# A change to a kernel

A Trainium2 kernel in Tile. Each change is traced through the code before it is run; then its result is given, and at the end why.

## The inputs

The reference program's inputs, by name, type and shape:

~~~text
x: float32 [32, 128, 128]
ctx_1024: float32 [32, 128, 128]
L0_xattn_Wq: float32 [128, 128]
L0_xattn_bq: float32 [128]
L0_xattn_Wk: float32 [128, 128]
L0_xattn_bk: float32 [128]
L0_xattn_Wv: float32 [128, 128]
L0_xattn_bv: float32 [128]
L0_xattn_Wo: float32 [128, 128]
L0_xattn_bo: float32 [128]
L0_ffn_conf_w: float32 [8, 128]
L0_ffn_conf_b: float32 [8]
L0_ffn_gate_w: float32 [8, 512, 128]
L0_ffn_up_w: float32 [8, 512, 128]
L0_ffn_down_w: float32 [8, 128, 512]
L0_ffn_wealth: float32 [8]
~~~

## The kernel

This version passes the check below.

~~~python
from contextlib import ExitStack
import concourse.bass as bass
import concourse.tile as tile
from concourse import mybir
from concourse._compat import with_exitstack
from concourse.bass import ds
from concourse.masks import make_identity
F32 = mybir.dt.float32
FR = mybir.dt.float32r
BF = mybir.dt.bfloat16
I32 = mybir.dt.int32
AF = mybir.ActivationFunctionType
ALU = mybir.AluOpType
AX = mybir.AxisListType
PSUM = bass.MemoryType.PSUM
DRAM = bass.MemoryType.DRAM
NB, P, D = 32, 128, 128
H, DH = 16, 8
E, FF = 8, 512
NC = FF // P
E, FF = 8, 512
NC = FF // P
GS = [8, 8, 8, 8]
TT = 256
CAP = NB * P + TT
PADROW = E * CAP
RW = D + E + 1
EPS = 1e-5
GU = 2 * FF
WW = GU + NC * D
NTILES = (2 * NB * P + E * (TT - 1)) // TT
class Background:
    def __init__(self):
        self.q = []
    def add(self, gen):
        self.q.append(gen)
    def step(self, n=1):
        while n and self.q:
            try:
                next(self.q[0])
                n -= 1
            except StopIteration:
                self.q.pop(0)
    def drain(self):
        while self.q:
            self.step()
@with_exitstack
def build(ctx, tc, x_d, ctxT_d, wqkv_d, wo_d, woT_d, brow_d, bo_d, borow_d, confw_d,
          confb_d, wealth_d, w_d, out):
    nc = tc.nc
    V, S, GP, PE, SP = nc.vector, nc.scalar, nc.gpsimd, nc.tensor, nc.sync
    ET = mybir.EngineType
    ctx.enter_context(tc.manual_schedule(engines={ET.PE, ET.DVE, ET.Activation, ET.SP}))
    cp = ctx.enter_context(tc.tile_pool(name="c", bufs=1))
    dp = ctx.enter_context(tc.tile_pool(name="d", bufs=1, space=DRAM))
    pp = ctx.enter_context(tc.tile_pool(name="p", bufs=8, space=PSUM))
    wp = ctx.enter_context(tc.tile_pool(name="w", bufs=2))
    def bank():
        return pp.tile([P, 512], F32, tag="ps", name="ps", bufs=8)
    def C(shape, dt, name):
        return cp.tile(shape, dt, name=name, tag=name)
    def T(shape, name, bufs=2, dt=F32, tag=None):
        return wp.tile(shape, dt, name=name, tag=tag or name, bufs=bufs)
    S.preload_act_table_set("natural_log_exp_and_others")
    XS = dp.tile([PADROW + TT, RW], F32, name="XS")
    bg = Background()
    xg, cg = {}, {}
    def load_x(b0, b1):
        t = C([P, b1 - b0, D], F32, f"x{b0}")
        SP.dma_start(t, x_d[b0:b1].rearrange("b p h -> p b h"))
        for b in range(b0, b1):
            xg[b] = t[:, b - b0, :]
    def load_c(b0, b1):
        t = T([P, 4 * P], "cT", 3)
        SP.dma_start(t[:, :(b1 - b0) * P], ctxT_d[:, b0 * P:b1 * P])
        for b in range(b0, b1):
            cg[b] = t[:, (b - b0) * P:(b - b0 + 1) * P]
    def load(name, shape, src):
        t = C(shape, F32, name)
        SP.dma_start(t, src)
        return t
    load_x(0, 2)
    wqkv = load("wqkv", [P, 3 * D], wqkv_d)
    confw = load("confw", [E, D], confw_d)
    braw = load("braw", [P, 3 * D], brow_d)
    load_c(0, 2)
    woT = load("woT", [P, D], woT_d)
    wo = C([P, D + E], F32, "wo")
    SP.dma_start(wo[:, :D], wo_d)
    boraw = C([P, D + E], F32, "boraw")
    SP.dma_start(boraw[:, :D], borow_d)
    bo = load("bo", [P, 1], bo_d)
    load_x(2, 8)
    load_c(2, 4)
    confb = load("confb", [P, E], confb_d)
    wealth = load("wealth", [P, E], wealth_d)
    ident = C([P, P], F32, "ident")
    make_identity(nc, ident)
    ones = C([P, P], BF, "ones")
    GP.memset(ones, 1.0)
    b3 = C([P, 3 * D], BF, "b3")
    GP.memset(b3, 0.0)
    brow = C([P, 3 * D + E], BF, "brow")
    GP.memset(brow, 0.0)
    GP.memset(brow[96:97, 0:256], 1.0)
    neg1 = C([P, 1], F32, "neg1")
    GP.memset(neg1, -1.0)
    bo3 = C([P, D + E], BF, "bo3")
    GP.memset(bo3, 0.0)
    tri = C([P, P], F32, "tri")
    GP.memset(tri, 1.0)
    GP.affine_select(out=tri, in_=tri, compare_op=ALU.is_ge, fill=0.0, base=0,
                     pattern=[[1, P]], channel_multiplier=-1)
    it_i = C([P, 64], I32, "it_i")
    GP.iota(it_i, pattern=[[1, 64]], base=0, channel_multiplier=0)
    ids = C([P, NB], I32, "ids")
    GP.iota(ids, pattern=[[P, NB]], base=0, channel_multiplier=1)
    def rsqrt(y, a, v):
        V.tensor_scalar(y.bitcast(I32), v.bitcast(I32), -0.5, 1597463007.0, ALU.mult, ALU.add)
        yield
        for _ in range(3):
            V.tensor_tensor(a, y, y, ALU.mult)
            yield
            V.scalar_tensor_tensor(a, a, -0.5, v, ALU.mult, ALU.mult)
            yield
            V.scalar_tensor_tensor(y, a, 1.5, y, ALU.add, ALU.mult)
            yield
    ln1 = {}
    def norm1(b0, b1, here):
        n = b1 - b0
        nm, m2, r, a = (C([P, n], F32, f"{k}{b0}") for k in ("l1nm", "l1m2", "l1r", "l1a"))
        if here:
            for i in range(n):
                bst = T([P, 6], "bst", 2)
                mv = T([P, 2], "mv", 2)
                V.bn_stats(bst, xg[b0 + i])
                V.bn_aggr(mv, bst)
                V.tensor_scalar(nm[:, i:i + 1], mv[:, 0:1], -1.0, None, ALU.mult)
                V.tensor_scalar(m2[:, i:i + 1], mv[:, 1:2], EPS, None, ALU.add)
        else:
            for i in range(n):
                S.activation(T([P, D], "junk", 2), xg[b0 + i], AF.Identity, accum_out=nm[:, i:i + 1])
                yield
            V.tensor_scalar(nm, nm, -1.0 / D, None, ALU.mult)
            yield
            for i in range(n):
                S.activation(T([P, D], "junk", 2), xg[b0 + i], AF.Square, bias=nm[:, i:i + 1],
                             accum_out=m2[:, i:i + 1])
                yield
            V.tensor_scalar(m2, m2, 1.0 / D, EPS, ALU.mult, ALU.add)
            yield
        yield from rsqrt(r, a, m2)
        V.tensor_tensor(nm, nm, r, ALU.mult)
        yield
        V.tensor_tensor(m2, m2, r, ALU.mult)
        yield
        for i in range(n):
            ln1[b0 + i] = (r[:, i:i + 1], nm[:, i:i + 1], m2[:, i:i + 1])
    for _ in norm1(0, 2, True):
        pass
    def split3(f, raw, n):
        a0 = T([P, 3 * D], "ex", 2, BF)
        a1 = T([P, 3 * D], "kv", 2, BF)
        r1 = T([P, 3 * D], "m")
        V.tensor_copy(a0[:, :n], raw)
        V.tensor_tensor(r1[:, :n], raw, a0[:, :n], ALU.subtract)
        V.tensor_copy(a1[:, :n], r1[:, :n])
        V.tensor_copy(f[0:1, :], a0[0:1, :n])
        V.tensor_copy(f[32:33, :], a1[32:33, :n])
        V.tensor_tensor(f[64:65, :], r1[64:65, :n], a1[64:65, :n], ALU.subtract)
    split3(b3, braw, 3 * D)
    V.tensor_copy(brow[0:96, 0:256], b3[0:96, 0:256])
    V.tensor_copy(brow[0:96, 264:392], b3[0:96, 256:384])
    cmean = C([E, 1], F32, "cmean")
    V.tensor_reduce(cmean, confw, AX.X, ALU.add)
    cwc = C([E, D], F32, "cwc")
    V.tensor_scalar(cmean, cmean, 1.0 / D, None, ALU.mult)
    V.tensor_scalar(cwc, confw, cmean, None, ALU.subtract)
    ps = bank()
    PE.transpose(ps[:, :E], cwc, ident[:E, :E])
    wq = C([P, D + E], F32, "wq")
    V.tensor_copy(wq[:, D:], ps[:, :E])
    V.tensor_copy(wq[:, :D], wqkv[:, 0:D])
    def late_setup():
        ps = bank()
        PE.matmul(ps[:, :E], lhsT=woT, rhs=wq[:, D:], start=True, stop=True)
        V.tensor_copy(wo[:, D:], ps[:, :E])
        borep = T([P, P], "ex")
        V.tensor_copy(borep, bo.to_broadcast([P, P]))
        ps = bank()
        PE.matmul(ps[:, :E], lhsT=borep, rhs=wq[:, D:], start=True, stop=True)
        V.tensor_copy(boraw[:, D:], ps[:, :E])
        split3(bo3, boraw, D + E)
    stri = C([P, P], BF, "stri")
    it = C([P, 64], F32, "it")
    code = C([P, E], F32, "code")
    ebase = C([P, E], F32, "ebase")
    thr = C([P, E, 16], F32, "thr")
    thr0 = C([P, E, 16], F32, "thr0")
    pad = C([P, 2, RW], F32, "pad")
    pid = C([P, 2], I32, "pid")
    zr = C([P, 2, D], F32, "zr")
    base = [C([P, E], BF, "base0")]
    done = C([P, E], F32, "done")
    def later_setup():
        GP.memset(pad, 0.0)
        GP.iota(pid, pattern=[[P, 2]], base=NB * P, channel_multiplier=1)
        GP.memset(zr, 0.0)
        GP.memset(base[0], 0.0)
        GP.memset(done, 0.0)
        SP.dma_start(out[NB * P:NB * P + TT, :].rearrange("(a p) h -> p a h", p=P), zr)
        V.tensor_tensor(stri, tri, ident, ALU.subtract)
        yield
        V.tensor_copy(it, it_i)
        yield
        V.tensor_scalar(code, it[:, :E], -1.0, float(E), ALU.mult, ALU.add)
        yield
        V.tensor_scalar(ebase, it[:, :E], float(CAP), None, ALU.mult)
        yield
        V.tensor_scalar(thr, it[:, 0:16].unsqueeze(1).to_broadcast([P, E, 16]), float(TT), float(TT),
                        ALU.mult, ALU.add)
        yield
        V.tensor_scalar(thr0, thr, float(TT), None, ALU.subtract)
        yield
        V.tensor_copy(pad[:, :, RW - 1:RW].bitcast(I32), pid.unsqueeze(2))
        pad_rows(XS[PADROW:PADROW + TT, :])
        yield
    st = {}
    grp = {}
    for g, n in enumerate(GS):
        for i in range(n):
            grp[sum(GS[:g]) + i] = (g, i)
    x1g, lgg, ssg, m2g, rtg, posg, cnt = {}, {}, {}, {}, {}, {}, {}
    def xn_act(b):
        while b not in ln1:
            bg.step()
        r, nmr, _ = ln1[b]
        xn = T([P, D], "xn")
        S.activation(xn, xg[b], AF.Identity, bias=nmr, scale=r)
        st[b] = dict(xn=xn)
    def xn_T(b):
        ps = bank()
        PE.transpose(ps[:, :P], st[b]["xn"], ident)
        xnT = T([P, P], "xnT")
        S.copy(xnT, ps[:, :P])
        st[b]["xnT"] = xnT
    def qkv(b):
        d = st[b]
        pa = bank()
        c = cg[b]
        PE.matmul(pa[:, 0:392], lhsT=ones, rhs=brow, start=True, stop=False)
        PE.matmul(pa[:, 0:128], lhsT=c, rhs=wqkv[:, D:2 * D], start=False, stop=False)
        PE.matmul(pa[:, 264:392], lhsT=c, rhs=wqkv[:, 2 * D:3 * D], start=False, stop=False)
        PE.matmul(pa[:, 128:264], lhsT=d["xnT"], rhs=wq, start=False, stop=True)
        ex = T([P, 256], "ex")
        S.activation(ex, pa[:, 0:256], AF.Exp, bias=neg1)
        vc = T([P, E + D], "vc", 6)
        S.copy(vc, pa[:, 256:392])
        kq = T([P, 256], "kq", 3)
        V.scalar_tensor_tensor(kq, ex, 1.0, pa[:, 0:256], ALU.min, ALU.max)
        kv = T([P, DH, H, DH], "kv")
        GP.tensor_tensor(
            kv, vc[:, E:].rearrange("p (h k) -> p h k", h=H).unsqueeze(1).to_broadcast([P, DH, H, DH]),
            kq[:, 0:128].rearrange("p (h d) -> p d h", h=H).unsqueeze(3).to_broadcast([P, DH, H, DH]),
            ALU.mult)
        d.update(vc=vc, kq=kq, kv=kv)
    def zsum(b):
        d = st[b]
        pz = bank()
        PE.matmul(pz[:, :P], lhsT=d["kq"][:, 128:256], rhs=tri, start=True, stop=True)
        y0 = T([P, P], "y0", 4)
        S.activation(y0, pz[:, :P], AF.Ln)
        S.activation(y0, y0, AF.Exp, scale=-1.0)
        d.update(pz=pz, y0=y0)
    def zfix(b):
        d = st[b]
        a = T([P, P], "za")
        V.scalar_tensor_tensor(a, d["pz"][:, :P], -1.0, d["y0"], ALU.mult, ALU.mult)
        d.update(za=a)
    def sums(b, i):
        d = st[b]
        kv = d["kv"].rearrange("p d h k -> p (d h k)")
        if i == 0:
            d["m"] = T([P, DH, H, DH], "m")
        m = d["m"]
        ps = bank()
        PE.matmul(ps, lhsT=tri, rhs=kv[:, 512 * i:512 * i + 512], start=True, stop=True)
        q = d["kq"][:, 128:256].rearrange("p (h d) -> p d h", d=DH)[:, 4 * i:4 * i + 4, :]
        V.tensor_tensor(m[:, 4 * i:4 * i + 4], ps.rearrange("p (d h k) -> p d h k", h=H, k=DH),
                        q.unsqueeze(3).to_broadcast([P, 4, H, DH]), ALU.mult)
    def half(b):
        m = st[b]["m"]
        V.tensor_tensor(m[:, 0:4], m[:, 0:4], m[:, 4:8], ALU.add)
    def resT(b):
        d = st[b]
        m = d["m"].rearrange("p d h k -> p d (h k)")
        ps = bank()
        for i in range(4):
            PE.matmul(ps[:, :P], lhsT=m[:, i, :], rhs=ident, start=(i == 0), stop=(i == 3))
        d["pr"] = ps
    def oT(b):
        d = st[b]
        t, o = T([P, P], "rt0"), T([P, P], "oT")
        V.tensor_tensor(t, d["pr"][:, :P], d["y0"], ALU.mult)
        V.scalar_tensor_tensor(o, d["za"], 2.0, t, ALU.add, ALU.mult)
        d["oT"] = o
    def proj(b):
        d = st[b]
        pw = bank()
        PE.matmul(pw[:, :D + E], lhsT=ones, rhs=bo3, start=True, stop=False)
        PE.matmul(pw[:, :D + E], lhsT=d["oT"], rhs=wo, start=False, stop=True)
        d["pw"] = pw
    def resid(b):
        d = st.pop(b)
        pw = d["pw"]
        g, i = grp[b]
        if i == 0:
            x1g[g] = T([P, GS[g], D], "x1")
            lgg[g] = T([P, GS[g], E], "lg")
            ssg[g] = T([P, GS[g]], "ss")
            m2g[g] = T([P, GS[g]], "m2")
        V.scalar_tensor_tensor(x1g[g][:, i, :], pw[:, :D], 1.0, xg[b], ALU.mult, ALU.add,
                               accum_out=ssg[g][:, i:i + 1])
        V.tensor_scalar(ssg[g][:, i:i + 1], ssg[g][:, i:i + 1], -1.0 / D, None, ALU.mult)
        V.scalar_tensor_tensor(lgg[g][:, i, :], d["vc"][:, :E], ln1[b][2], pw[:, D:D + E], ALU.mult, ALU.add)
        S.activation(T([P, D], "junk", 2), x1g[g][:, i, :], AF.Square, bias=ssg[g][:, i:i + 1],
                     accum_out=m2g[g][:, i:i + 1])
    def bc(ap, n):
        return ap.unsqueeze(2).to_broadcast([P, n, E])
    def eb(ap, n):
        return ap.unsqueeze(1).to_broadcast([P, n, E])
    def route(g):
        G = GS[g]
        b0 = sum(GS[:g])
        x1, lg, nm, m2 = x1g.pop(g), lgg.pop(g), ssg.pop(g), m2g.pop(g)
        q = SP.dma_start(out[b0 * P:(b0 + G) * P, :].rearrange("(b p) h -> p b h", p=P), x1)
        tc.declare_no_dep(q.ins, group="add", reason="other tokens")
        r, a = T([P, G], "l2r"), T([P, G], "l2a")
        V.tensor_scalar(m2, m2, 1.0 / D, EPS, ALU.mult, ALU.add)
        yield
        yield from rsqrt(r, a, m2)
        V.tensor_tensor(nm, nm, r, ALU.mult)
        yield
        rt = T([P, G, RW], "rt")
        GP.tensor_copy(rt[:, :, RW - 1:RW].bitcast(I32), ids[:, b0:b0 + G].unsqueeze(2))
        def t3(name, dt=F32):
            return T([P, G, E], name, 2, dt, "r_" + name)
        def t2(name, dt=F32):
            return T([P, G], name, 2, dt, "r_" + name)
        bid = t3("bid")
        V.tensor_tensor(bid, lg, bc(r, G), ALU.mult)
        yield
        V.tensor_tensor(bid, bid, eb(confb, G), ALU.add)
        yield
        S.activation(bid, bid, AF.Exp, scale=-1.0)
        yield
        hs = list(range(G))
        def h1():
            if hs:
                i = hs.pop(0)
                S.activation(rt[:, i, 0:D], x1[:, i, :], AF.Identity, bias=nm[:, i:i + 1], scale=r[:, i:i + 1])
        h1()
        V.tensor_scalar(bid, bid, 1.0, None, ALU.add)
        yield
        V.reciprocal(bid, bid)
        yield
        V.tensor_tensor(bid, bid, eb(wealth, G), ALU.mult)
        yield
        sel, top = [], []
        for k in range(2):
            m = t2(f"m{k}")
            V.tensor_reduce(m, bid, AX.X, ALU.max)
            yield
            h1()
            c = t3("cd")
            V.tensor_tensor(c, bid, bc(m, G), ALU.is_equal)
            yield
            h1()
            V.tensor_tensor(c, c, eb(code, G), ALU.mult)
            yield
            mx = t2("mx")
            V.tensor_reduce(mx, c, AX.X, ALU.max)
            yield
            h1()
            s = t3(f"s{k}")
            V.tensor_tensor(s, c, bc(mx, G), ALU.is_equal)
            yield
            sel.append(s)
            top.append(m)
            if k == 0:
                V.scalar_tensor_tensor(bid, s, -1e30, bid, ALU.mult, ALU.add)
                yield
            h1()
        w1, w2 = t2("w1"), t2("w2")
        V.tensor_tensor(w2, top[1], top[0], ALU.subtract)
        yield
        S.activation(w2, w2, AF.Exp)
        yield
        while hs:
            h1()
            yield
        sb = t3("sb", BF)
        V.tensor_tensor(sb, sel[0], sel[1], ALU.add)
        yield
        cum = T([P, G + 1, E], "cum", 2, BF)
        V.tensor_copy(cum[:, 0, :], base[g])
        yield
        for i in range(G):
            V.tensor_tensor(cum[:, i + 1, :], cum[:, i, :], sb[:, i, :], ALU.add)
            yield
        base.append(cum[:, G, :])
        ps = bank()
        PE.matmul(ps[:, 0:G * E], lhsT=stri, rhs=sb.rearrange("p g e -> p (g e)"), start=True, stop=False)
        PE.matmul(ps[:, 0:G * E], lhsT=ones, rhs=cum[:, 0:G, :].rearrange("p g e -> p (g e)"),
                  start=False, stop=True)
        PE.matmul(ps[:, G * E:G * E + E], lhsT=ones, rhs=cum[:, G, :], start=True, stop=True)
        V.tensor_scalar(w1, w2, 1.0, None, ALU.add)
        yield
        V.reciprocal(w1, w1)
        yield
        pos = t3("pos")
        V.tensor_tensor(pos, ps[:, 0:G * E].rearrange("p (g e) -> p g e", e=E), eb(ebase, G), ALU.add)
        yield
        n = T([P, E], "cnt", 2)
        V.tensor_copy(n, ps[:, G * E:G * E + E])
        yield
        V.tensor_tensor(w2, w2, w1, ALU.mult)
        yield
        u1, u2, p1, p2 = t3("u1"), t3("u2"), t3("p1"), t3("p2")
        V.tensor_tensor(p1, pos, sel[0], ALU.mult)
        yield
        V.tensor_tensor(p2, pos, sel[1], ALU.mult)
        yield
        V.tensor_tensor(u1, sel[0], bc(w1, G), ALU.mult)
        yield
        V.tensor_tensor(u2, sel[1], bc(w2, G), ALU.mult)
        yield
        pf = T([P, 2, G], "pf")
        posi = T([P, 2, G], "posi", 2, I32)
        V.tensor_reduce(pf[:, 0, :], p1, AX.X, ALU.add)
        yield
        V.tensor_reduce(pf[:, 1, :], p2, AX.X, ALU.add)
        yield
        V.tensor_tensor(rt[:, :, D:D + E], u1, u2, ALU.add)
        yield
        V.tensor_copy(posi, pf)
        yield
        cnt[g], rtg[g], posg[g] = n, rt, posi
    def scatter(b):
        g, i = grp[b]
        for k in range(2):
            q = GP.indirect_dma_start(
                out=XS[:, :], out_offset=bass.IndirectOffsetOnAxis(ap=posg[g][:, k, i:i + 1], axis=0),
                in_=rtg[g][:, i, :], in_offset=None)
            tc.declare_no_dep(q.ins, group="xs", reason="every row is written once")
            tc.declare_no_dep(q.ins, group="ld", reason="rows of later tiles")
            tc.add_to_no_dep_group("xs", q.ins)
    def pad_rows(dst):
        q = SP.dma_start(dst.rearrange("(a p) r -> p a r", p=P), pad)
        tc.declare_no_dep(q.ins, group="xs", reason="rows behind an expert's last")
        tc.declare_no_dep(q.ins, group="ld", reason="rows behind an expert's last")
        tc.add_to_no_dep_group("xs", q.ins)
    plan = {}
    def assign(g, N, last):
        n = cnt[g]
        def t1(name, w=E, dt=F32):
            return T([P, w], name, 1, dt, "a_" + name)
        if last:
            rp = t1("rp")
            V.tensor_tensor(rp, n, ebase, ALU.add)
            yield
            rpi = t1("rpi", E, I32)
            V.tensor_copy(rpi, rp)
            yield
            for e in range(E):
                rv = SP.value_load(rpi[0:1, e:e + 1], min_val=0, max_val=PADROW)
                pad_rows(XS[ds(rv, TT), :])
        cmp_ = T([P, E, 16], "cmp", 1)
        V.tensor_tensor(cmp_, n.unsqueeze(2).to_broadcast([P, E, 16]), thr0 if last else thr,
                        ALU.is_gt if last else ALU.is_ge)
        yield
        av = t1("av")
        V.tensor_reduce(av, cmp_, AX.X, ALU.add)
        yield
        V.tensor_tensor(av, av, done, ALU.subtract)
        yield
        cum = av
        for sh in (1, 2, 4):
            c2 = t1(f"cum{sh}")
            V.tensor_tensor(c2[:, sh:], cum[:, sh:], cum[:, :E - sh], ALU.add)
            V.tensor_copy(c2[:, :sh], cum[:, :sh])
            yield
            cum = c2
        oh = T([P, N, E], f"oh{g}", 1)
        le = T([P, N, E], f"le{g}", 1)
        V.tensor_tensor(le, eb(cum, N), bc(it[:, :N], N), ALU.is_le)
        yield
        bse = t1("bse")
        V.tensor_tensor(bse, done, av, ALU.add)
        yield
        V.tensor_scalar(oh[:, :, 0:1], le[:, :, 0:1], -1.0, 1.0, ALU.mult, ALU.add)
        V.tensor_tensor(oh[:, :, 1:], le[:, :, :E - 1], le[:, :, 1:], ALU.subtract)
        yield
        V.tensor_tensor(bse, bse, cum, ALU.subtract)
        yield
        e_f = t1("ef", N)
        V.tensor_reduce(e_f, le, AX.X, ALU.add)
        yield
        V.scalar_tensor_tensor(bse, bse, float(TT), ebase, ALU.mult, ALU.add)
        yield
        V.tensor_tensor(le, oh, eb(bse, N), ALU.mult)
        yield
        row = t1("row", N)
        V.tensor_reduce(row, le, AX.X, ALU.add)
        yield
        V.scalar_tensor_tensor(row, it[:, :N], float(TT), row, ALU.mult, ALU.add)
        yield
        reg = T([P, 2, N], f"reg{g}", 1, I32)
        if last:
            inv = t1("inv", N)
            V.tensor_scalar(inv, e_f, float(E), float(PADROW), ALU.is_equal, ALU.mult)
            yield
            V.tensor_tensor(row, row, inv, ALU.add)
            yield
            V.tensor_scalar(row, row, float(PADROW), None, ALU.min)
            V.tensor_scalar(e_f, e_f, float(E - 1), None, ALU.min)
            yield
        else:
            al = t1("al")
            V.tensor_reduce(al, oh.rearrange("p t e -> p e t"), AX.X, ALU.add)
            yield
            V.tensor_tensor(done, done, al, ALU.add)
            yield
        V.tensor_scalar(reg[:, 1, :], e_f, float(WW), None, ALU.mult)
        V.tensor_copy(reg[:, 0, :], row)
        yield
        plan[g] = (reg, oh)
    tiles = {}
    def t_load(t, reg, oh, i):
        rv = SP.value_load(reg[0:1, 0, i:i + 1], min_val=0, max_val=PADROW)
        ev = SP.value_load(reg[0:1, 1, i:i + 1], min_val=0, max_val=(E - 1) * WW)
        wt = T([P, WW], "wt", 3)
        SP.dma_start(wt, w_d[:, ds(ev, WW)])
        xs = T([P, 2, RW], "xs", 4)
        q = SP.dma_start(xs, XS[ds(rv, TT), :].rearrange("(a p) r -> p a r", p=P))
        tc.add_to_no_dep_group("ld", q.ins)
        tiles[t] = dict(wt=wt, xs=xs, oh=oh[:, i, :])
    def t_in(t):
        z = tiles[t]
        xs, wt = z["xs"], z["wt"]
        ps = bank()
        for a in range(2):
            PE.transpose(ps[:, a * P:(a + 1) * P], xs[:, a, 0:D], ident)
        xh, xl = T([P, TT], "xh", 2, FR), T([P, TT], "xl", 2, FR)
        S.copy(xh, ps[:, :TT])
        V.tensor_tensor(xl, ps[:, :TT], xh.bitcast(F32), ALU.subtract)
        z.update(xh=xh, xl=xl, wh=T([P, GU], "wh", 2, FR), wl=T([P, GU], "wl", 2, FR),
                 hT=T([P, NC, TT], "hT"))
    def t_split(t, i):
        z = tiles[t]
        o = slice(512 * i, 512 * i + 512)
        S.copy(z["wh"][:, o], z["wt"][:, o])
        V.tensor_tensor(z["wl"][:, o], z["wt"][:, o], z["wh"][:, o].bitcast(F32), ALU.subtract)
    def t_weight(t):
        z = tiles[t]
        wm, w = T([P, 2, E], "wm"), T([P, 2], "wsel", 3)
        V.tensor_tensor(wm, z["xs"][:, :, D:D + E], z["oh"].unsqueeze(1).to_broadcast([P, 2, E]), ALU.mult)
        V.tensor_reduce(w, wm, AX.X, ALU.add)
        z["w"] = w
    def t_gu(t, c):
        z = tiles[t]
        ps = bank()
        for j in range(2):
            o = ps[:, j * TT:(j + 1) * TT]
            s = slice(256 * c + P * j, 256 * c + P * j + P)
            PE.matmul(o, lhsT=z["wh"][:, s], rhs=z["xh"], start=True, stop=False)
            PE.matmul(o, lhsT=z["wh"][:, s], rhs=z["xl"], start=False, stop=False)
            PE.matmul(o, lhsT=z["wl"][:, s], rhs=z["xh"], start=False, stop=True)
        sg = T([P, TT], "sg", 3)
        S.activation(sg, ps[:, 0:TT], AF.Silu)
        V.tensor_tensor(z["hT"][:, c, :], sg, ps[:, TT:2 * TT], ALU.mult)
    def t_down(t, c):
        z = tiles[t]
        if c == 0:
            z["py"] = bank()
        for a in range(2):
            PE.matmul(z["py"][:, a * P:(a + 1) * P], lhsT=z["hT"][:, c, a * P:(a + 1) * P],
                      rhs=z["wt"][:, GU + c * D:GU + (c + 1) * D],
                      start=(c == 0 and a == 0), stop=(c == NC - 1), skip_group_check=True)
    def t_out(t):
        z = tiles.pop(t)
        y = T([P, 2, D], "y", 3)
        for a in range(2):
            S.activation(y[:, a, :], z["py"][:, a * P:(a + 1) * P], AF.Copy, scale=z["w"][:, a:a + 1])
        for a in range(2):
            q = GP.indirect_dma_start(
                out=out, out_offset=bass.IndirectOffsetOnAxis(ap=z["xs"][:, a, RW - 1:RW].bitcast(I32), axis=0),
                in_=y[:, a, :], in_offset=None, compute_op=ALU.add)
            tc.declare_no_dep(q.ins, group=f"add{t}", reason="other tokens")
            tc.add_to_no_dep_group(f"add{t}", q.ins)
            tc.add_to_no_dep_group("add", q.ins)
    load_c(4, 8)
    load_x(8, 16)
    L1 = [(2, 8), (8, 16), (16, 24), (24, 32)]
    ready = []
    xn_act(0)
    xn_T(0)
    NS1 = sum(GS[:-1]) - 7
    for m in range(NB + 4):
        def live(k):
            return 0 <= m - k < NB
        if m == 0:
            for _ in norm1(2, 8, True):
                pass
            bg.add(later_setup())
        if m + 1 < NB:
            xn_act(m + 1)
        if live(4):
            resid(m - 4)
            g, i = grp[m - 4]
            if i == GS[g] - 1:
                bg.add(route(g))
                def then(g=g):
                    ready.extend(b for b in grp if grp[b][0] == g)
                    if g == len(GS) - 2:
                        yield from assign(g, NS1, False)
                    yield
                bg.add(then())
        bg.step(1)
        if live(3):
            oT(m - 3)
        bg.step(1)
        if live(0):
            qkv(m)
        bg.step(2)
        if m == 0:
            late_setup()
        if live(1):
            sums(m - 1, 0)
            bg.step(2)
            sums(m - 1, 1)
            bg.step(1)
            half(m - 1)
        bg.step(2)
        if live(2):
            resT(m - 2)
        if live(1):
            zsum(m - 1)
        bg.step(1)
        if m + 1 < NB:
            xn_T(m + 1)
        if live(3):
            proj(m - 3)
        bg.step(1)
        if live(1):
            zfix(m - 1)
        bg.step(1)
        if m in (1, 4, 17):
            b0 = {1: 8, 4: 16, 17: 24}[m]
            bg.add(norm1(b0, b0 + 8, False))
            if b0 + 16 <= NB:
                load_x(b0 + 8, b0 + 16)
        if m % 4 == 1 and m + 7 + 4 <= NB:
            load_c(m + 7, m + 11)
        if ready:
            scatter(ready.pop(0))
    g1, g2 = len(GS) - 2, len(GS) - 1
    def tail():
        while ready:
            scatter(ready.pop(0))
            yield
        yield from assign(g2, NTILES - NS1, True)
    bg.add(tail())
    while g1 not in plan:
        bg.step()
    def ld(t):
        if t >= NTILES:
            return
        g, i = (g1, t) if t < NS1 else (g2, t - NS1)
        while g not in plan:
            bg.step()
        t_load(t, *plan[g], i)
    ld(0)
    ld(1)
    t_in(0)
    t_split(0, 0)
    t_split(0, 1)
    t_weight(0)
    for t in range(NTILES):
        ld(t + 2)
        n = t + 1 < NTILES
        t_gu(t, 0)
        bg.step(4)
        if t > 0:
            t_down(t - 1, 3)
            t_out(t - 1)
        if n:
            t_split(t + 1, 0) if t + 1 in tiles and "wh" in tiles[t + 1] else None
        t_gu(t, 1)
        bg.step(4)
        t_down(t, 0)
        if n:
            t_in(t + 1)
            t_split(t + 1, 0)
        t_gu(t, 2)
        bg.step(4)
        t_down(t, 1)
        if n:
            t_split(t + 1, 1)
            t_weight(t + 1)
        t_gu(t, 3)
        bg.step(4)
        t_down(t, 2)
    t_down(NTILES - 1, 3)
    t_out(NTILES - 1)
def layout(a):
    import numpy as np
    A = np.ascontiguousarray
    f = "L0_ffn_"
    t = "L0_xattn_"
    rep = lambda v: A(np.broadcast_to(v, (P, v.shape[-1])))
    return dict(
        x=a["x"],
        ctxT=A(a["ctx_1024"].reshape(NB * P, D).T),
        wqkv=A(np.concatenate([a[t + "Wq"], a[t + "Wk"], a[t + "Wv"]], 1)),
        wo=a[t + "Wo"],
        woT=A(a[t + "Wo"].T),
        brow=rep(np.concatenate([a[t + "bk"], a[t + "bq"], a[t + "bv"]])),
        bo=A(a[t + "bo"].reshape(D, 1)),
        borow=rep(a[t + "bo"]),
        confw=a[f + "conf_w"],
        confb=rep(a[f + "conf_b"]),
        wealth=rep(a[f + "wealth"]),
        w=A(np.concatenate([
            np.stack([a[f + "gate_w"].reshape(E, NC, P, D), a[f + "up_w"].reshape(E, NC, P, D)], 2)
            .transpose(4, 0, 1, 2, 3).reshape(D, E, GU),
            a[f + "down_w"].transpose(0, 2, 1).reshape(E, NC, P, D).transpose(2, 0, 1, 3).reshape(P, E, NC * D),
        ], 2).reshape(P, E * WW)),
    )
def kernel(**inputs):
    import numpy as np
    import concourse.bacc as bacc
    from concourse.bass_utils import run_bass_kernel_spmd
    arrays = layout({k: np.asarray(v) for k, v in inputs.items()})
    nc = bacc.Bacc("TRN2", target_bir_lowering=False, num_devices=1)
    ins, args = {}, []
    for n, v in arrays.items():
        ins[f"in_{n}_dram"] = np.ascontiguousarray(v)
        args.append(nc.dram_tensor(f"in_{n}_dram", v.shape, mybir.dt.from_np(v.dtype), kind="ExternalInput").ap())
    out = nc.dram_tensor("out_0_dram", (NB * P + TT, D), F32, kind="ExternalOutput").ap()
    with tile.TileContext(nc) as tc:
        build(tc, *args, out)
    r = run_bass_kernel_spmd(nc, [ins], core_ids=[0])
    return r.results[0]["out_0_dram"][:NB * P].reshape(NB, P, D)
~~~

## The check

Each version is built for the chip and then run in the instruction-level simulator with its race detector on. The run must end, and the outputs must be finite and agree with the reference within bounds. A version can fail by a data race, a semaphore race, a deadlock, NaN or inf, wrong values, a read of memory that it has not written, or a refusal by the build. The simulator fills memory that was never written with NaN and refuses most reads of bytes that still belong to an earlier tile. Tile gives a tile its slot at its first write; tiles of one tag take their slots in the order in which the code first writes them, while other ready work may be reordered; a deadlock over slots is found when the kernel is built.

## Change 1, to the kernel above

~~~diff
--- before.py
+++ after.py
@@ -50,7 +50,7 @@
     nc = tc.nc
     V, S, GP, PE, SP = nc.vector, nc.scalar, nc.gpsimd, nc.tensor, nc.sync
     ET = mybir.EngineType
-    ctx.enter_context(tc.manual_schedule(engines={ET.PE, ET.DVE, ET.Activation, ET.SP}))
+    ctx.enter_context(tc.manual_schedule(engines={ET.PE, ET.DVE, ET.Activation, ET.Pool, ET.SP}))
     cp = ctx.enter_context(tc.tile_pool(name="c", bufs=1))
     dp = ctx.enter_context(tc.tile_pool(name="d", bufs=1, space=DRAM))
     pp = ctx.enter_context(tc.tile_pool(name="p", bufs=8, space=PSUM))
@@ -259,10 +259,12 @@
         kq = T([P, 256], "kq", 3)
         V.scalar_tensor_tensor(kq, ex, 1.0, pa[:, 0:256], ALU.min, ALU.max)
         kv = T([P, DH, H, DH], "kv")
-        GP.tensor_tensor(
-            kv, vc[:, E:].rearrange("p (h k) -> p h k", h=H).unsqueeze(1).to_broadcast([P, DH, H, DH]),
-            kq[:, 0:128].rearrange("p (h d) -> p d h", h=H).unsqueeze(3).to_broadcast([P, DH, H, DH]),
-            ALU.mult)
+        vb = vc[:, E:].rearrange("p (h k) -> p h k", h=H).unsqueeze(1).to_broadcast([P, 4, H, DH])
+        kb = kq[:, 0:128].rearrange("p (h d) -> p d h", h=H)
+        for i in range(2):
+            GP.tensor_tensor(kv[:, 4 * i:4 * i + 4], vb,
+                             kb[:, 4 * i:4 * i + 4].unsqueeze(3).to_broadcast([P, 4, H, DH]), ALU.mult)
+            scatter_next()
         d.update(vc=vc, kq=kq, kv=kv)
     def zsum(b):
         d = st[b]
@@ -446,15 +448,20 @@
         V.tensor_copy(posi, pf)
         yield
         cnt[g], rtg[g], posg[g] = n, rt, posi
-    def scatter(b):
+    def scatter(b, k):
         g, i = grp[b]
-        for k in range(2):
-            q = GP.indirect_dma_start(
-                out=XS[:, :], out_offset=bass.IndirectOffsetOnAxis(ap=posg[g][:, k, i:i + 1], axis=0),
-                in_=rtg[g][:, i, :], in_offset=None)
-            tc.declare_no_dep(q.ins, group="xs", reason="every row is written once")
-            tc.declare_no_dep(q.ins, group="ld", reason="rows of later tiles")
-            tc.add_to_no_dep_group("xs", q.ins)
+        q = GP.indirect_dma_start(
+            out=XS[:, :], out_offset=bass.IndirectOffsetOnAxis(ap=posg[g][:, k, i:i + 1], axis=0),
+            in_=rtg[g][:, i, :], in_offset=None)
+        tc.declare_no_dep(q.ins, group="xs", reason="every row is written once")
+        tc.declare_no_dep(q.ins, group="ld", reason="rows of later tiles")
+        tc.add_to_no_dep_group("xs", q.ins)
+    def scatter_next():
+        if ready:
+            scatter(*ready.pop(0))
+    def apart():
+        GP.memset(T([P, 1], "apart", 1), 0.0)
+    ready = []
     def pad_rows(dst):
         q = SP.dma_start(dst.rearrange("(a p) r -> p a r", p=P), pad)
         tc.declare_no_dep(q.ins, group="xs", reason="rows behind an expert's last")
@@ -593,6 +600,8 @@
         for a in range(2):
             S.activation(y[:, a, :], z["py"][:, a * P:(a + 1) * P], AF.Copy, scale=z["w"][:, a:a + 1])
         for a in range(2):
+            if a:
+                apart()
             q = GP.indirect_dma_start(
                 out=out, out_offset=bass.IndirectOffsetOnAxis(ap=z["xs"][:, a, RW - 1:RW].bitcast(I32), axis=0),
                 in_=y[:, a, :], in_offset=None, compute_op=ALU.add)
@@ -602,7 +611,6 @@
     load_c(4, 8)
     load_x(8, 16)
     L1 = [(2, 8), (8, 16), (16, 24), (24, 32)]
-    ready = []
     xn_act(0)
     xn_T(0)
     NS1 = sum(GS[:-1]) - 7
@@ -621,7 +629,7 @@
             if i == GS[g] - 1:
                 bg.add(route(g))
                 def then(g=g):
-                    ready.extend(b for b in grp if grp[b][0] == g)
+                    ready.extend((b, k) for b in grp if grp[b][0] == g for k in range(2))
                     if g == len(GS) - 2:
                         yield from assign(g, NS1, False)
                     yield
@@ -662,12 +670,11 @@
                 load_x(b0 + 8, b0 + 16)
         if m % 4 == 1 and m + 7 + 4 <= NB:
             load_c(m + 7, m + 11)
-        if ready:
-            scatter(ready.pop(0))
     g1, g2 = len(GS) - 2, len(GS) - 1
     def tail():
         while ready:
-            scatter(ready.pop(0))
+            scatter_next()
+            apart()
             yield
         yield from assign(g2, NTILES - NS1, True)
     bg.add(tail())
~~~

### Trace

1. The hunks, in order.
   - `manual_schedule` gains `ET.Pool`, so Pool instructions keep code order.
   - `qkv`: the single Pool product into `kv` becomes two halves, `kv[:, 4*i:4*i+4]`, each followed by `scatter_next()`.
   - `scatter(b, k)` now issues one indirect DMA. It reads `posg[g]` (tag `posi`, bufs 2) and `rtg[g]` (tag `rt`, bufs 2) and writes `XS`.
   - `scatter_next`, `apart` (tag `apart`, [P,1], bufs 1) and an earlier `ready = []` are new.
   - `t_out`: an `apart()` stands between the two accumulating scatters. The later `ready = []` goes.
   - `then`: `ready` receives (b, k) pairs, 16 per group.
   - The main loop loses its scatter at the end of each trip. `tail` does one scatter plus `apart()` per yield.

2. Halves of `kv`. The tile is [P, 8, 16, 8]. Trip i=0 writes d 0..3 and i=1 writes d 4..7. `vb` is [P,4,16,8] with a zero step on d. `kb[:, 4i:4i+4].unsqueeze(3)` is [P,4,16,1] broadcast to [P,4,16,8], so the shapes match. All operands are SBUF, which suits GpSimd (it has no PSUM access). `sums(b, i)` reads columns 512*i to 512*i+511, which are d 4i..4i+3. Every byte is written, and the products are the old ones.

3. Names. `ready` is a local of `build`, set before the first `qkv(0)`. `ready.extend` and `pop` mutate that one list, and deleting the second assignment leaves a single binding. `scatter(*ready.pop(0))` unpacks (b, k). At `qkv(0)` the list is empty, so nothing is issued. Closed.

4. `apart`. A memset of a one-buffer tile, with no reader. Each new tile follows the release of the previous one, whose only accessor is an earlier Pool memset. Growth is one small padded slot. It closes at `GP.memset(T([P, 1], "apart", 1), 0.0)`.

5. Does code order on Pool meet a slot wait that only a later Pool instruction can satisfy? The candidates are `rt` and `posi`, two slots each, read by the scatters. `route(g)` first writes `rt` through `GP.tensor_copy(rt[:, :, RW - 1:RW]...)`. For g=2 this needs group 0's scatters finished, and for g=3 group 1's. When each scatter is written in the code must therefore be counted.

6. Steps per trip m: 1 + 1 + 2, then 2 + 1 inside `live(1)`, then 2 + 1 + 1 + 1. That is 12 with `live(1)` and 9 without. `StopIteration` does not consume a step.

7. Yields of `route`, G=8:
   - m2 1, rsqrt 1+3*3=10, nm 1: 12. The `rt` copy runs in step 13, just before `bid`'s yield.
   - bid through wealth, 6 more: 18.
   - k=0 has 6 and k=1 has 5: 29.
   - w2 and its exp: 31. `h1` has been called 9 times, so `hs` is empty and its loop adds none.
   - sb 32, first cum 33, eight cum adds 41.
   - w1, reciprocal, pos, n, w2: 46. p1, p2, u1, u2: 50. pf twice, rt, posi: 54.

   The 55th step enters `then` and runs `ready.extend`. `norm1(..., False)` has 8+1+8+1+10+1+1 = 30 yields.

8. Group 0. `route(0)` is added at m=11, with the earlier norms finished. Trips 11..14 give 48 steps, and the 55th is the seventh step of m=15, after `qkv(15)`. The 16 entries go two per `qkv`, at m=16..23. `route(2)` is added at m=27, and its `rt` copy is step 13, in m=28. Group 0 is finished by then, so this pair closes.

9. Group 1. `norm1(24, 32)` is added at the end of m=17 and takes 12 steps of m=18, 12 of m=19 and 6 of m=20. `route(1)`, added at m=19, waits behind it: 6 steps in m=20 and 48 in m=21..24, making 54. The 55th is the first step of m=25, before `qkv(25)`. `qkv` is guarded by `live(0)`, so it runs only to m=31. Trips m=25..31 are seven calls, 14 scatters, covering blocks 8..14. Entries (15, 0) and (15, 1) remain.

10. Could anything issue those two during m=32..35? The lines `if ready: scatter(ready.pop(0))` at trip end are gone, and `scatter_next` is called only in `qkv` and `tail`. So no. Before the change, the trip-end scatter handled blocks 8..15 at m=25..32, including trips without `qkv`. That timing agrees with the passing version. The count is also not delicate: to finish group 1, its entries would have to be ready before `qkv(24)`, about nine steps earlier.

11. When is `rt` of group 3 written? `route(2)` takes 48 steps in m=27..30 and reaches `then` at the seventh step of m=31. `assign(2)` has 18 yields and `then` one more: 6 in m=31, 12 in m=32, 1 in m=33. The queue is then empty. `resid(31)` at m=35 adds `route(3)`, which receives 9 steps. After the loop `tail()` is added behind `route(3)` and `then(3)`. Plan 2 already exists, so `while g1 not in plan` does nothing. In tile t=0 the first `bg.step(4)` brings steps 10..13, and step 13 writes the Pool `tensor_copy` into `rt` of group 3. `tail` starts only after step 55, so scatters (15, 0) and (15, 1) follow on Pool.

12. Consequence. `rt` of group 3 is the fourth tile of a two-slot tag. Group 2 holds one slot. The other is group 1's, whose release depends on every accessor, including `in_=rtg[g][:, i, :]` for block 15. Pool order puts the group 3 copy before those DMAs. The copy waits for the slot, the slot waits for the scatters, and the scatters wait behind the copy. Without `ET.Pool` a ready scatter might have moved ahead; the changed first line removes that freedom. `posi` has the same reuse distance but is met later.

13. Remaining places. The tail now issues half as many DMAs per step, so some group 2 rows reach `XS` later relative to `ld(t)`, and the scatters declare no dependence on group `ld`. That could affect values, depending on expert counts the printed lines do not give. It would matter only in a kernel that builds. The two scatters in `t_out` keep their order and their group declarations. `y` has three slots and `xs` four, and their readers in `t_out(t-1)` are written before the slots' reuse.

14. Weighing. The possible late `XS` rows depend on data and need a run. The slot cycle on `rt` follows from fixed Python counts and is met while the schedule is built. The forecast is a deadlock: group 3's `rt` copy against block 15's scatters.

Verdict before the run: it deadlocks (chance of passing: 4 in 100).

### Result

The version deadlocked.

~~~text
DeadlockException: Deadlock detected!
Tile rt_2622 (needed by I-2623, InstTensorCopy from kernel.py::347) is waiting for a slot of tag 'rt' (without tag= or offset=, a tile's tag is its name) of pool 'w' (bufs=2); all of that tag's slots are held by rt_1649, rt_2116.
Tile wt_2721 (needed by I-2722, InstDMACopy from kernel.py::550) is waiting for a slot of tag 'wt' (without tag= or offset=, a tile's tag is its name) of pool 'w' (bufs=3); all of that tag's slots are held by wt_2543, wt_2565, wt_2605.
If the tiles on a line above must be live at the same time, raise bufs= for their tag or give some of them another tag.
  line 758, in kernel: with tile.TileContext(nc) as tc:
~~~

## Trying a fix

Steps 9 to 12 found it: rt_2622 is group 3's `rt`, I-2623 its Pool copy, and rt_1649 and rt_2116 are the tiles of groups 1 and 2. The wt_2721 line follows from it. Block 15's scatters must be written before that copy; a loop before `bg.add(tail())` does this.

~~~diff
--- before.py
+++ after.py
@@ -678,4 +678,7 @@
             yield
         yield from assign(g2, NTILES - NS1, True)
+    while ready:
+        apart()
+        scatter_next()
     bg.add(tail())
     while g1 not in plan:
~~~

The loop writes both scatters of block 15 and the sixteen of group 2 after step 9 of `route(3)`; the `rt` copy is in step 13, so Pool order no longer closes a cycle. All group 2 rows also precede `ld(0)`, which removes the late-row risk of step 13. `tail` keeps 16 scatters, well ahead of tile 17. The risk left is the burst of 18 scatters or a hidden Pool order fault. Chance of passing: 86 in 100.

The patched version passed the check.

The run confirms that the reported cycle is gone in the check; the patched version was not run on a chip. The patch cures the fault but adds more order than needed: two scatters had to move, and 18 did, so `ld(0)` now follows all group 2 scatters and their spacing in `tail` is lost. "Block 15's scatters must be written before that copy" is too strong: by the code, a third `rt` slot would also break the cycle.

## Why change 1 failed

The rule that decides the case is that a slot stays held until every accessor of its tile is done, while Pool now keeps code order. The message shows which tiles hold the slots, and the printed schedule line shows that Pool keeps code order. Before the change the trip-end `scatter(ready.pop(0))` wrote block 15 at m=32, before the `rt` copy of `route(3)`. The wait reaches ScalarE through `h1()`, which writes the same `rt`; tile 0's later work likely stalls behind it, so its `wt` is not freed for the fourth load.

On a chip. The build stops while the instructions are being ordered, so no program exists and nothing reaches a chip.

The trace in hindsight. The forecast of a deadlock was right, by the real cause. Steps 9, 11 and 12 decided it: two entries left, and the group 3 copy before `tail`. Step 10 is false where it says "about nine steps earlier": the last step before `qkv(24)` is the second of m=24, and the entries came at the first of m=25, so eleven steps. Step 12 did not follow the cycle to ScalarE, which likely explains the `wt` line. On step 13's doubt about late group 2 rows: the failing version never ran, and the patched version writes all those scatters before `ld(0)`.

To carry over. When readers of a rotating tile are moved, or an engine is put in fixed order, check for each generation that no reader still to come has to wait, in its engine's order or through other engines, behind the write that waits for its slot. A reader written later is harmless where nothing holds it behind that write. Count also the trips where a call site no longer runs.
